# A change to a kernel

A Trainium2 kernel in raw Bass. Each change is traced through the code before it is run; then its result is given, and at the end why.

## The inputs

From the reference program:

~~~python
kernel_name = 'mk_xattn_ffn_d1_seqx_r4_51f25f'
~~~

The reference program's inputs, by name, type and shape:

~~~text
x: float32 [4, 512, 512]
itok_BxS_13_99985: int32 [4, 512]
ctx_2048: float32 [4, 512, 512]
L0_ffn_router_w: float32 [8, 512]
L0_ffn_wg: float32 [8, 512, 512]
L0_ffn_wu: float32 [8, 512, 512]
L0_ffn_wd: float32 [8, 512, 512]
~~~

## The kernel

This version passes the check below. Parts that the changes do not touch are left out, as marked.

~~~python
from contextlib import ExitStack
import concourse.bass as bass
from concourse import mybir
ALU = mybir.AluOpType
ACT = mybir.ActivationFunctionType
X = mybir.AxisListType.X
F32 = mybir.dt.float32
F32R = mybir.dt.float32r
BF16 = mybir.dt.bfloat16
F16 = mybir.dt.float16
I16 = mybir.dt.int16
I32 = mybir.dt.int32
# ... lines 13 to 19 left out
B1 = TILES + E1 - 1
B2 = TILES + E2 - 1
MATS = 3 * E2
# ... lines 23 to 28 left out
ROW = D + 8
RSTD, INV, SCALE, NEG, TOKEN, CUBE = range(D, D + 6)
BEYOND = 1.0e9
EARLY, EARLY_AFTER = 5, 14
# ... lines 33 to 35 left out
RING, ROWS = 5, 3
# ... lines 37 to 40 left out
EXTRA = (21, 22)
ORDER = [m for m in range(MATS) if m not in EXTRA]
ABOVE = 2
assert len(ORDER) == TICKS + ABOVE
X_MATRIX = 19
X_USERS = range(RING - 1, B1, RING)
SUM_PIECES = 4
EXTRA_CUTS = (0, 704, 1376, 2048)
SCALE_PIECES = len(EXTRA_CUTS) - 1
FIRST_PIECE = (3, 11)
EXTRA_SUMS = {FIRST_PIECE[i] + j: (i, j) for i in range(2) for j in range(SUM_PIECES)}
EXTRA_TOTAL = {FIRST_PIECE[i] + SUM_PIECES: i for i in range(2)}
EXTRA_MEAN = {FIRST_PIECE[i] + SUM_PIECES + 1: i for i in range(2)}
EXTRA_SCALES = {FIRST_PIECE[i] + SUM_PIECES + 1 + j: (i, j) for i in range(2) for j in range(SCALE_PIECES)}
EXTRA_CUT = {FIRST_PIECE[i] + SUM_PIECES + 1 + SCALE_PIECES: i for i in range(2)}
def moe_program(nc, x_in, tokens_in, ctx_in, router_in, weights_in, out):
    with ExitStack() as whole:
# ... lines 58 to 64 left out
        ternary = sb("ternary", [P, MATS * K * D], BF16)
# ... lines 66 to 71 left out
        row = [sb(f"row{i}", [P, ROW], F32) for i in range(ROWS)]
# ... lines 73 to 77 left out
        before = sb("before", [P, P], F32)
# ... lines 79 to 108 left out
        abs_sum = sb("abs_sum", [P, 2 * len(ORDER)], F32)
# ... lines 110 to 112 left out
        w_mean = sb("w_mean", [P, MATS], F32)
        w_scale = sb("w_scale", [P, MATS], F32)
# ... lines 115 to 118 left out
        ln2 = [sb(f"ln2_{i}", [P, 5], F32) for i in range(2)]
# ... lines 120 to 124 left out
        store_at = [sb(f"store_at{i}", [P, 1], I32) for i in range(ROWS)]
# ... lines 126 to 133 left out
        early_reached, late_reached = sb("early_reached", [P, E2 + 2], F32), sb("late_reached", [P, RUNS + 2], F32)
        early_delta, late_delta = sb("early_delta", [P, E2 + 2], F32), sb("late_delta", [P, RUNS + 2], F32)
        expert_step = sb("expert_step", [P, RUNS], F32)
        in_run = [sb(f"in_run{i}", [P, RUNS], F32) for i in range(2)]
        picked = [sb(f"picked{i}", [P, RUNS + 2], F32) for i in range(2)]
        slot_block = [sb(f"slot_block{i}", [P, 2], F32) for i in range(2)]
        base = [sb(f"base{i}", [P, 1], I32) for i in range(2)]
        expert2 = [sb(f"expert2_{i}", [P, 1], I32) for i in range(2)]
        bound = sb("bound", [P, E2], I32)
        gu_mean, gud_mean = sb("gu_mean", [P, RUNS], F32), sb("gud_mean", [P, RUNS], F32)
        slot_means = [sb(f"slot_means{i}", [P, 2], F32) for i in range(2)]
        spread = sb("spread", [P, 2 * B2], F32)
        by_slot = [sb("by_slot0", [P, 2 * EARLY], F32), sb("by_slot1", [P, 2 * (B2 - EARLY)], F32)]
        cap_scale, down_size = sb("cap_scale", [P, B2], F32), sb("down_size", [P, B2], F32)
        least_max = sb("least_max", [P, B2], F32)
        out_scale = sb("out_scale", [P, B2], F32)
        fac = [sb(f"fac{i}", [P, 3], F32) for i in range(2)]
        with ExitStack() as inner:
            stack.append(inner)
            h = sb("h", [P, D], F32)
            hT_lo = sb("hT_lo", [P, D], F32R)
            ctx_hi = sb("ctx_hi", [P, E1 * K * D], F32R)
            ctx_lo = sb("ctx_lo", [P, E1 * K * D], F32R)
            stack.pop()
        t8 = [sb(f"t8_{i}", [P, D], I16) for i in range(2)]
        qT = [sb(f"qT{i}", [P, D], BF16) for i in range(2)]
        relu, relu2 = sb("relu", [P, D], F32), sb("relu2", [P, D], F32)
        prod = [sb(f"prod{i}", [P, D], F32) for i in range(2)]
        r8 = sb("r8", [P, D], I16)
        rT = [sb(f"rT{i}", [P, D], BF16) for i in range(2)]
        late_rows = sb("late_rows", [P, (B2 - EARLY) * ROW], F32)
        def spare(matrix, n, dt):
            first = matrix * K * D
            return ternary[:, first:first + n].bitcast(dt)
        row_hot = spare(12, TILES * P, F16).rearrange("p (t r) -> p t r", t=TILES)
# ... lines 169 to 174 stand in the diff
        def staged_of(i):
            return staged_early[i - 2] if i in (2, 3) else staged[i % 2][:, :]
        assert EXTRA[1] == MATS - 2
        extra = ctx_raw[E1 - 1]
        def cols_of(slots, col, n=1):
            if slots[0] < EARLY:
                tile, first = staged[slots[0] // 3], slots[0] % 3
            else:
                tile, first = late_rows, slots[0] - EARLY
            if len(slots) == 1:
                return tile[:, first * ROW + col:first * ROW + col + n]
            three = tile[:, first * ROW:(first + len(slots)) * ROW].rearrange("p (s c) -> p s c", c=ROW)
            return three[:, :, col:col + n]
        hT_ps, pT_ps, x1T_ps, y_ps = bank[0], bank[1], bank[2], bank[3]
        a_ps = [bank[4], bank[5]]
        counts_ps, mean_ps, logits_ps = bank[6][:, 0:E2], bank[6], bank[7]
        tT_ps = bank[0][:, 0:D // 2].bitcast(BF16)
        g_ps, u_ps = [bank[4], bank[3]], [bank[1], bank[2]]
        rT_ps, d_ps = bank[7][:, 0:D // 2].bitcast(BF16), [bank[5], bank[6]]
        router_ps = bank[4][:, 0:E2]
        by_slot_ps = [bank[3][:, 0:2 * EARLY], bank[6][:, 256:256 + 2 * (B2 - EARLY)]]
        def down_bank(b):
            return {B2 - 2: u_ps[1], B2 - 1: g_ps[1]}.get(b, d_ps[b % 2])
        made, token_in, router_landed = sem("made"), sem("token_in"), sem("router_landed")
        iota_read, part_made = sem("iota_read"), sem("part_made")
        consts_ready = sem("consts_ready")
        ctx_in_sem = [sem(f"ctx_in{e}") for e in range(E1)]
        ctx_hi_ready, ctx_lo_ready = sem("ctx_hi_ready"), sem("ctx_lo_ready")
        router_sum_ready, router_mean_ready, centred = (
            sem(n) for n in ("router_sum_ready", "router_mean_ready", "centred"))
        sorting, sort_pe, placing = sem("sorting"), sem("sort_pe"), sem("placing")
        hot_ready, pool_hot_ready = sem("hot_ready"), sem("pool_hot_ready")
        flagged, blocks_hot_ready, pool_hi_ready = sem("flagged"), sem("blocks_hot_ready"), sem("pool_hi_ready")
        table_read, sorted1, experts1_ready, tables1_ready, gathering = (
# ... lines 209 to 213 left out
        dve_part, act_part, cut_ready = sem("dve_part"), sem("act_part"), sem("cut_ready")
# ... lines 215 to 229 left out
        row_out = [sem(f"row_out{i}") for i in range(ROWS)]
# ... lines 231 to 242 left out
        def landed(b):
            return 16 * (b // ROWS + 1)
        def group_of(s):
            return next(i for i, slots in enumerate(GROUPS) if s in slots)
        block = whole.enter_context(nc.Block())
        @block.sync
        def _(sp):
# ... lines 250 to 253 left out
            def load_weights(i):
                if i in (2, 3):
                    sp.dma_start(staged_of(i), weights_in[ORDER[i]]).then_inc(staged_early_in[i - 2], 16)
# ... lines 257 to 261 left out
                sp.dma_start(staged_of(i), weights_in[ORDER[i]]).then_inc(staged_in[i % 2], 16)
# ... lines 263 to 271 left out
            for i in range(4, len(ORDER)):
# ... lines 273 to 276 left out
                if i == FIRST_PIECE[0] + ABOVE + 1:
                    sp.wait_ge(ctx_lo_ready, E1)
                    sp.dma_start(extra, weights_in[EXTRA[0]]).then_inc(extra_in, 16)
                if i == FIRST_PIECE[1] + ABOVE + 1:
                    sp.wait_ge(extra_part, SCALE_PIECES)
                    sp.dma_start(extra, weights_in[EXTRA[1]]).then_inc(extra_in, 16)
# ... lines 283 to 286 left out
            for b in range(EARLY_AFTER - ROWS + 1, EARLY_AFTER + 1):
                sp.wait_ge(row_out[b % ROWS], landed(b))
            for s in range(EARLY):
                if s % 3 == 0:
                    sp.wait_ge(dve_part, len(ORDER) - 1 + s // 3)
                    sp.wait_ge(act_part, len(ORDER) - 1 + s // 3)
# ... lines 293 to 300 left out
            for b in range(B1 - ROWS, B1):
                sp.wait_ge(row_out[b % ROWS], landed(b))
# ... lines 303 to 312 left out
        def _(pool):
# ... lines 314 to 341 left out
            pool.memset(gud_mean[:, 2 * E2:], 1.0).then_inc(made, 1)
            for r in row:
                pool.memset(r[:, CUBE + 1:], 0.0).then_inc(made, 1)
            pool.wait_ge(iota_read, 1)
            pool.memset(part_of_block, 1.0 / P).then_inc(part_made, 1)
            pool.wait_ge(placing, 1)
            wide = [P, TILES, B1]
            for t in range(POOL_TILES):
                pool.tensor_scalar(row_hot[:, t, :], iota16[:, :], place_row[:, t:t + 1], None, ALU.is_equal)\
                    .then_inc(pool_hot_ready, 1)
                if t == 0:
                    pool.wait_ge(flagged, 1)
                    pool.tensor_tensor(block_hot, block_hot, token1[:, :, None].to_broadcast(wide), ALU.mult)\
                        .then_inc(blocks_hot_ready, 1)
            def gather(b):
                if not 0 <= b < B1:
                    return
                if b == RING - 1:
                    pool.wait_ge(ctx_lo_ready, 2)
                if b >= RING:
                    pool.wait_ge(x1_ready, b - RING + 1)
                pool.indirect_dma_start(x[b % RING], None, x_in,
                                        bass.IndirectOffsetOnAxis(ap=gather1[:, b:b + 1], axis=0),
                                        bounds_check=N - 1, oob_is_err=False).then_inc(x_in_sem[b % RING], 16)
            def high_halves(e):
                pool.wait_ge(ctx_lo_ready, e)
                pool.wait_ge(ctx_in_sem[e], 16)
                pool.tensor_copy(ctx_hi[:, e * K * D:(e + 1) * K * D], ctx_raw[e]).then_inc(pool_hi_ready, 1)
            def inverse_deviation(b):
                if not 0 <= b < B1:
                    return
                if b >= 2:
                    pool.wait_ge(p_ready, b - 1)
                pool.wait_ge(var_ready, b + 1)
                pool.tensor_tensor(rstd1[b % 2][:, :], var_eps[b % 2][:, :], half_powers[:, 0:1], ALU.pow)\
                    .then_inc(rstd1_ready, 1)
            def quantising(b):
                if not 0 <= b < B1:
                    return
                s, r = ln2[b % 2], row[b % ROWS]
                pool.wait_ge(squares_ready, b + 1)
                pool.tensor_scalar(s[:, 2:3], s[:, 1:2], 1e-10 / D, 1e-10 * EPS, ALU.mult, ALU.add).then_inc(norm2, 1)
                pool.tensor_copy(r[:, TOKEN:TOKEN + 1].bitcast(I32), gather1[:, b:b + 1]).then_inc(norm2, 1)
                pool.wait_ge(norm2, 7 * b + 1)
                pool.wait_ge(largest_ready, b + 1)
                pool.tensor_tensor(r[:, RSTD:INV + 1], s[:, 2:4], half_powers[:, :], ALU.pow).then_inc(norm2, 1)
                pool.wait_ge(norm2, 7 * b + 3)
                pool.tensor_scalar(r[:, SCALE:SCALE + 1], r[:, INV:INV + 1], r[:, RSTD:RSTD + 1], QMAX,
                                   ALU.min, ALU.mult).then_inc(norm2, 1)
                pool.tensor_scalar(s[:, 4:5], r[:, INV:INV + 1], s[:, 3:4], r[:, RSTD:RSTD + 1],
                                   ALU.mult, ALU.mult).then_inc(norm2, 1)
                pool.wait_ge(norm2, 7 * b + 5)
                pool.tensor_scalar(s[:, 4:5], s[:, 4:5], 1.0, 1.0 / QMAX, ALU.max, ALU.mult).then_inc(norm2, 1)
                pool.wait_ge(norm2, 7 * b + 6)
                pool.tensor_scalar(r[:, CUBE:CUBE + 1], s[:, 4:5], s[:, 4:5], s[:, 4:5],
                                   ALU.mult, ALU.mult).then_inc(norm2, 1)
            def place(b):
                if not 0 <= b < B1:
                    return
                if b >= ROWS:
                    pool.wait_ge(row_out[b % ROWS], landed(b - ROWS))
                pool.wait_ge(index_ready, b + 1)
                pool.tensor_scalar(store_at[b % ROWS][:, :], index_f[b % 2][:, :], pad1[:, b:b + 1], None, ALU.add)\
                    .then_inc(store_at_ready, 1)
            def store(b):
                if not 0 <= b < B1:
                    return
                pool.wait_ge(store_at_ready, b + 1)
                pool.wait_ge(norm2, 7 * b + 7)
                pool.indirect_dma_start(x1_rows, bass.IndirectOffsetOnAxis(ap=store_at[b % ROWS][:, :], axis=0),
                                        row[b % ROWS][:, :], None, bounds_check=SCRATCH_ROWS - 1, oob_is_err=False)\
                    .then_inc(row_out[b % ROWS], 16)
            pool.wait_ge(sorted1, 1)
            gather(0)
            pool.memset(fence[:, :1], 0.0).then_inc(gathering, 1)
            gather(1)
            pool.memset(fence[:, 1:2], 0.0).then_inc(gathering, 1)
            gather(2)
            inverse_deviation(0)
            gather(3)
            inverse_deviation(1)
            high_halves(2)
            gather(4)
            inverse_deviation(2)
            high_halves(3)
            inverse_deviation(3)
            pool.wait_ge(tables1_ready, 1)
            for t in range(TICKS):
                if t >= 2:
                    gather(t + 3)
                quantising(t - 2)
                place(t - 3)
                store(t - 3)
                if t >= 2:
                    inverse_deviation(t + 2)
            def factors_of(group):
                slots = list(GROUPS[group])
                few = slice(slots[0], slots[-1] + 1)
                late = slots[0] >= EARLY
                first, n = (EARLY, B2 - EARLY) if late else (0, EARLY)
                gu, gud = (by_slot[late][:, i * n + slots[0] - first:i * n + slots[-1] + 1 - first, None] for i in (0, 1))
                for s in slots:
                    pool.wait_ge(x1_in[s], 16)
                pool.wait_ge(by_slot_ready, late + 1)
                pool.tensor_tensor(cap_scale[:, few, None], cols_of(slots, CUBE), gu, ALU.mult).then_inc(sizes, 1)
                pool.tensor_tensor(down_size[:, few, None], cols_of(slots, CUBE), gud, ALU.mult).then_inc(sizes, 1)
                pool.wait_ge(sizes, SIZES * group + 1)
                pool.tensor_tensor(least_max[:, few], cap_scale[:, few], minus_one[:, few], ALU.pow).then_inc(sizes, 1)
            def output_scale(b):
                pool.wait_ge(sizes, SIZES * (group_of(b) + 1))
                pool.wait_ge(amax_ready, b + 1)
                pool.tensor_scalar(out_scale[:, b:b + 1], fac[b % 2][:, 0:1], least_max[:, b:b + 1],
                                   down_size[:, b:b + 1], ALU.max, ALU.mult).then_inc(out_scale_ready, 1)
            def scatter(b):
                pool.wait_ge(out_ready, b + 1)
                pool.indirect_dma_start(out, bass.IndirectOffsetOnAxis(ap=cols_of([b], TOKEN).bitcast(I32), axis=0),
                                        cols_of([b], 0, D), None, bounds_check=N - 1, oob_is_err=False)\
                    .then_inc(out_done, 16)
            place(B1 - 2)
            factors_of(0)
            quantising(B1 - 1)
            place(B1 - 1)
            store(B1 - 2)
            store(B1 - 1)
            for u in range(STEPS):
                if 0 <= u - 1 < B2:
                    output_scale(u - 1)
                if 0 <= u - 4 < B2:
                    scatter(u - 4)
                for group in range(1, len(GROUPS)):
                    if u == GROUPS[group][0] - 1:
                        factors_of(group)
            pool.wait_ge(out_done, 16 * B2)
        @block.scalar
        def _(act):
            act.preload_act_table(ACT.Silu)
            def high_halves(e):
                act.wait_ge(ctx_in_sem[e], 16)
                nc.scalar.activation(ctx_hi[:, e * K * D:(e + 1) * K * D], ctx_raw[e], ACT.Copy)\
                    .then_inc(ctx_hi_ready, 1)
            def sum_abs(i):
                if i >= len(ORDER):
                    return
                m = ORDER[i]
                if m == X_MATRIX:
                    act.wait_ge(x1_ready, X_USERS[-1] + 1)
                if m > EXTRA[1]:
                    act.wait_ge(extra_part, SCALE_PIECES * len(EXTRA))
                if i in (2, 3):
                    act.wait_ge(staged_early_in[i - 2], 16)
                else:
                    act.wait_ge(staged_in[i % 2], 16 * (i // 2 + (i < 2)))
                nc.scalar.activation(ternary[:, m * K * D:(m + 1) * K * D], staged_of(i), ACT.Abs,
                                     accum_out=abs_sum[:, 2 * i:2 * i + 1]).then_inc(abs_ready, 1)
            def scale_part(i):
                m = ORDER[i]
                act.wait_ge(w_scale_ready, i + 1)
                nc.scalar.activation(ternary[:, m * K * D + DVE_COLS:(m + 1) * K * D].bitcast(I16),
                                     staged_of(i)[:, DVE_COLS:], ACT.Copy, scale=w_scale[:, m:m + 1])\
                    .then_inc(act_part, 1)
            def sum_piece(x, j):
                n = K * D // SUM_PIECES
                act.wait_ge(extra_in, 16 * (x + 1))
                if x or j:
                    act.wait_ge(extra_abs_ready, SUM_PIECES * x + j)
                nc.scalar.activation(dump[:, :], extra[:, j * n:(j + 1) * n], ACT.Abs,
                                     accum_out=extra_sum[:, SUM_PIECES * x + j:SUM_PIECES * x + j + 1])\
                    .then_inc(extra_abs_ready, 1)
            def scale_piece(x, j):
                m, first, end = EXTRA[x], EXTRA_CUTS[j], EXTRA_CUTS[j + 1]
                act.wait_ge(extra_scale_ready, x + 1)
                if j == 0:
                    act.wait_ge(extra_abs_ready, SUM_PIECES * (x + 1))
                else:
                    act.wait_ge(extra_part, SCALE_PIECES * x + j)
                nc.scalar.activation(ternary[:, m * K * D + first:m * K * D + end].bitcast(I16),
                                     extra[:, first:end], ACT.Copy, scale=w_scale[:, m:m + 1])\
                    .then_inc(extra_part, 1)
# ... lines 520 to 524 left out
            def square(b):
# ... lines 526 to 530 left out
                nc.scalar.activation(squares[:, :], row[b % ROWS][:, 0:D], ACT.Square,
                                     bias=row[b % ROWS][:, NEG:NEG + 1],
                                     accum_out=ln2[b % 2][:, 1:2]).then_inc(squares_ready, 1)
# ... lines 534 to 576 left out
            def evict_rT(b):
                if not 0 <= b < B2:
                    return
                act.wait_ge(rT_ps_ready, b + 1)
                if b >= 2:
                    act.wait_ge(d_ready, b - 1)
                nc.scalar.activation(rT[b % 2][:, :], rT_ps.bitcast(I16), ACT.Copy).then_inc(rT_ready, 1)
            def copy_by_slot(late):
                act.wait_ge(blocks_ready, late + 1)
                nc.scalar.activation(by_slot[late][:, :], by_slot_ps[late], ACT.Copy).then_inc(by_slot_ready, 1)
            def quantise_prod(b):
                if not 0 <= b < B2:
                    return
                act.wait_ge(r_scale_ready, b + 1)
                if b >= 1:
                    act.wait_ge(rT_ps_ready, b)
                nc.scalar.activation(r8[:, :], prod[b % 2][:, :], ACT.Copy, scale=fac[b % 2][:, 2:3])\
                    .then_inc(r8_ready, 1)
            high_halves(0)
            sum_abs(0)
            high_halves(1)
            sum_abs(1)
            scale_part(0)
            evict_hT(0)
            scale_part(1)
            silu(0)
            evict_hT(1)
            evict_pT(0)
            sum_abs(2)
            silu(1)
            evict_hT(2)
            scale_part(2)
            sum_abs(3)
            for t in range(2, TICKS):
                evict_pT(t - 1)
# ... lines 612 to 631 stand in the diff
            evict_tT(1)
            copy_by_slot(0)
            relu_square(0)
            evict_tT(2)
            relu_square(1)
            quantise_prod(0)
            evict_tT(3)
            for u in range(2, STEPS):
                relu_square(u)
                if u > 2:
                    evict_tT(u + 1)
                if u == 3:
                    copy_by_slot(1)
                evict_rT(u - 2)
                quantise_prod(u - 1)
        @block.vector
        def _(dve):
            chain = sem("chain")
            count = [0]
            def link(ins):
                count[0] += 1
                ins.then_inc(chain, 1)
                dve.wait_ge(chain, count[0])
            dve.wait_ge(made, 2)
            dve.tensor_copy(iota[:, :], iota_i[:, :])
            dve.tensor_copy(iota16[:, :], iota_i[:, :]).then_inc(iota_read, 1)
            dve.tensor_copy(token1[:, :], token1_i[:, :])
            dve.memset(at_least[:, 0:TILES], 1.0)
            dve.memset(at_least[:, E1 * TILES:], 0.0)
            dve.wait_ge(token_in, 16)
            for e in range(1, E1):
                last = dve.tensor_scalar(at_least[:, e * TILES:(e + 1) * TILES], token_ids[:, :],
                                         float(e * ID_STEP), None, ALU.is_ge)
            link(last)
            link(dve.tensor_tensor(member[:, :], at_least[:, 0:E1 * TILES], at_least[:, TILES:], ALU.subtract))
            m3 = member[:, :].rearrange("p (e t) -> p e t", e=E1)
            blocks, blocks_sum, excess, excess_sum, start, lift, per_expert = (small[:, i, :] for i in range(7))
            blocks = blocks.bitcast(I32)
            count_ps = bank[7][:, 256:256 + E1]
# ... lines 671 to 727 left out
            def low_half(e, part):
                first = part * K * D // 2
                cols = slice(e * K * D + first, e * K * D + first + K * D // 2)
                if part == 0:
                    dve.wait_ge(*((ctx_hi_ready, e + 1) if e < 2 else (pool_hi_ready, e - 1)))
                ins = dve.tensor_tensor(ctx_lo[:, cols], ctx_raw[e][:, first:first + K * D // 2],
                                        ctx_hi[:, cols].bitcast(F32), ALU.subtract)
                if part == 1:
                    ins.then_inc(ctx_lo_ready, 1)
            def mean_of(i):
                m = ORDER[i]
                dve.wait_ge(mean_ready, i + 1)
                dve.tensor_scalar(w_mean[:, m:m + 1], mean_ps[:, 64 + 2 * i:65 + 2 * i], 1.0 / (D * D), EPS,
                                  ALU.mult, ALU.max).then_inc(w_mean_ready, 1)
            def scale_of(i):
                m = ORDER[i]
                dve.wait_ge(w_mean_ready, i + 1)
                dve.reciprocal(w_scale[:, m:m + 1], w_mean[:, m:m + 1]).then_inc(w_scale_ready, 1)
            def scale_part(i):
                m = ORDER[i]
                dve.wait_ge(w_scale_ready, i + 1)
                dve.tensor_scalar(ternary[:, m * K * D:m * K * D + DVE_COLS].bitcast(I16),
                                  staged_of(i)[:, 0:DVE_COLS], w_scale[:, m:m + 1], None, ALU.mult)\
                    .then_inc(dve_part, 1)
            def limit(m):
                cols = slice(m * K * D, (m + 1) * K * D)
                dve.tensor_scalar(ternary[:, cols], ternary[:, cols].bitcast(I16), 1.0, -1.0, ALU.min, ALU.max)\
                    .then_inc(cut_ready, 1)
            def cut(i):
                dve.wait_ge(dve_part, i + 1)
                dve.wait_ge(act_part, i + 1)
                limit(ORDER[i])
# ... lines 760 to 763 left out
            def extra_mean(x, i):
                m = EXTRA[x]
                dve.tensor_scalar(w_mean[:, m:m + 1], mean_ps[:, 65 + 2 * i:66 + 2 * i], 1.0 / (D * D), EPS,
                                  ALU.mult, ALU.max).then_inc(extra_mean_ready, 1)
            def extra_scale(x):
                m = EXTRA[x]
                dve.wait_ge(extra_mean_ready, x + 1)
                dve.reciprocal(w_scale[:, m:m + 1], w_mean[:, m:m + 1]).then_inc(extra_scale_ready, 1)
            def extra_cut(x):
                dve.wait_ge(extra_part, SCALE_PIECES * (x + 1))
                limit(EXTRA[x])
# ... lines 775 to 798 left out
            def hT_rest(b):
                if not 0 <= b < B1:
                    return
                dve.wait_ge(hT_hi_ready, b + 1)
                dve.tensor_tensor(hT_lo[:, :], hT_ps[:, :], hT_hi[:, :].bitcast(F32), ALU.subtract)\
                    .then_inc(hT_lo_ready, 1)
# ... lines 805 to 818 left out
            def residual(b):
# ... lines 820 to 824 left out
                if b >= ROWS:
                    dve.wait_ge(row_out[b % ROWS], landed(b - ROWS))
                dve.scalar_tensor_tensor(row[b % ROWS][:, 0:D], y_ps[:, :], 1.0, x[b % RING], ALU.mult,
                                         ALU.add, accum_out=ln2[b % 2][:, 0:1]).then_inc(x1_ready, 1)
            def negative_mean(b):
# ... lines 830 to 832 left out
                dve.tensor_scalar(row[b % ROWS][:, NEG:NEG + 1], ln2[b % 2][:, 0:1], -1.0 / D, None, ALU.mult)\
                    .then_inc(mean2_ready, 1)
            def largest(b):
                if not 0 <= b < B1:
                    return
                dve.wait_ge(squares_ready, b + 1)
                dve.tensor_scalar(squares[:, :], squares[:, :], 0.0, 1e-37, ALU.max, ALU.max,
                                  accum_out=ln2[b % 2][:, 3:4]).then_inc(largest_ready, 1)
# ... lines 841 to 904 left out
            def early_slots():
                dve.wait_ge(counted, EARLY_AFTER + 1)
# ... lines 907 to 943 left out
            def mean_products():
# ... lines 945 to 948 left out
                dve.wait_ge(w_mean_ready, len(ORDER))
                dve.wait_ge(extra_mean_ready, len(EXTRA))
# ... lines 951 to 1005 left out
            mean_of(0)
            scale_of(0)
            low_half(0, 0)
            moments_of(0)
            aggregate(0)
            normalise(0)
            variance(0)
            mean_of(1)
            scale_of(1)
            low_half(0, 1)
            hT_rest(0)
            low_half(1, 0)
            moments_of(1)
            aggregate(1)
            normalise(1)
            variance(1)
            scale_part(0)
            gate(0)
            hT_rest(1)
            low_half(1, 1)
            scale_part(1)
            pT_rest(0)
            moments_of(2)
            aggregate(2)
            normalise(2)
            variance(2)
            low_half(2, 0)
            gate(1)
            mean_of(2)
            scale_of(2)
            hT_rest(2)
            low_half(2, 1)
            scale_part(2)
            moments_of(3)
            aggregate(3)
            variance(3)
            early, factors = early_slots(), mean_products()
            for t in range(2, TICKS):
                interlude = {EARLY_AFTER + 4: early, B1: factors}.get(t, iter(()))
                residual(t - 2)
                top_logits(t - 3)
                negative_mean(t - 2)
                if t == B1:
                    mean_of(t + ABOVE)
                next(interlude, None)
                choice(t - 3)
                if t == B1:
                    scale_of(t + ABOVE)
                next(interlude, None)
                one_hot(t - 3)
                next(interlude, None)
                pT_rest(t - 1)
                next(interlude, None)
                normalise(t + 1)
# ... lines 1060 to 1073 stand in the diff
                if t < B1:
                    mean_of(t + ABOVE)
                    if t in EXTRA_MEAN:
                        extra_mean(EXTRA_MEAN[t], t + ABOVE)
                    scale_of(t + ABOVE)
                    if t in EXTRA_MEAN:
                        extra_scale(EXTRA_MEAN[t])
                    scale_part(t + ABOVE)
# ... lines 1082 to 1116 stand in the diff
            quantise(2)
            product_of(0)
            row_index(B1 - 1)
            largest_product(0)
            product_scale(0)
            quantise(3)
            late = late_slots()
            next(late)
            product_of(1)
            for u in range(2, STEPS):
                next(late, None)
                next(late, None)
                if u > 2:
                    quantise(u + 1)
                next(late, None)
                next(late, None)
                largest_product(u - 1)
                next(late, None)
                product_scale(u - 1)
                next(late, None)
                next(late, None)
                output(u - 4)
                product_of(u)
        @block.tensor
        def _(pe):
            pe.wait_ge(made, 6)
            pe.wait_ge(sorting, 1)
            width = E1 * TILES
            pe.matmul(bank[7][:, 0:width], before[:, :], member[:, :], start=True, stop=False)
            pe.matmul(bank[7][:, 0:width], ones[:, :], earlier[:, :], start=False, stop=True)
            pe.wait_ge(part_made, 1)
            pe.matmul(bank[7][:, 256:256 + E1], part_of_block, small[:, 6, :], start=True,
                      stop=True).then_inc(sort_pe, 1)
            pe.wait_ge(router_sum_ready, 1)
            pe.matmul(router_ps, ones[:, :], router_sum[:, :], start=True, stop=True).then_inc(router_mean_ready, 1)
            pe.wait_ge(blocks_hot_ready, 1)
            for i in range(TILES - POOL_TILES):
                if i == TILES - POOL_TILES - 1:
                    for t in range(POOL_TILES):
# ... lines 1156 to 1186 left out
            def sum_mean(i):
                t = i - ABOVE
                n = 2 if t in EXTRA_MEAN else 1
                pe.wait_ge(abs_ready, i + 1)
                if n == 2:
                    pe.wait_ge(extra_total_ready, EXTRA_MEAN[t] + 1)
                if i >= 1:
                    pe.wait_ge(w_mean_ready, i)
                pe.matmul(mean_ps[:, 64 + 2 * i:64 + 2 * i + n], ones[:, :], abs_sum[:, 2 * i:2 * i + n],
                          start=False, stop=True, skip_group_check=True).then_inc(mean_ready, 1)
# ... lines 1197 to 1232 left out
            def transpose_x1(b):
# ... lines 1234 to 1238 left out
                transpose1(x1T_ps, row[b % ROWS]).then_inc(x1T_ready, 1)
# ... lines 1240 to 1249 left out
            def rank(b):
# ... lines 1251 to 1253 left out
                if b > EARLY_AFTER:
# ... lines 1255 to 1268 left out
            def product2(ps, left, e, kind):
                for k in range(K):
                    last = pe.matmul(ps[:, :], left[:, k * P:(k + 1) * P],
                                     ternary[:, bass.ds(e * (3 * K * D) + (kind * K + k) * D, D)],
                                     start=(k == 0), stop=(k == K - 1))
                return last
            ffn_expert = {}
            def load_ffn_expert(b):
                if not 0 <= b < B2:
                    return
                if b in (0, EARLY):
                    pe.wait_ge(experts2_ready, 1 if b < EARLY else 2)
                ffn_expert[b] = pe.value_load(expert2[b >= EARLY][b:b + 1, 0:1], min_val=0, max_val=E2 - 1)
            def spread_means(late):
                if late:
                    pe.wait_ge(counts_read, 2)
                else:
                    pe.wait_ge(x1_ready, B1)
                pe.wait_ge(spread_ready, late + 1)
                n = 2 * (B2 - EARLY) if late else 2 * EARLY
                pe.matmul(by_slot_ps[late], ones[:, :], spread[:, 0:n], start=True, stop=True).then_inc(blocks_ready, 1)
            def transpose_q(b):
                if not 0 <= b < B2:
                    return
                pe.wait_ge(t8_ready, b + 1)
                if b >= 1:
                    pe.wait_ge(qT_ready, b)
                else:
                    pe.wait_ge(hT_lo_ready, B1)
                transpose2(tT_ps, t8[b % 2]).then_inc(tT_ready, 1)
            def gate_product(b):
                if not 0 <= b < B2:
                    return
                pe.wait_ge(qT_ready, b + 1)
# ... lines 1303 to 1309 stand in the diff
                product2(g_ps[b % 2], qT[b % 2], ffn_expert[b], 0).then_inc(g_ready, 1)
            def up_product(b):
                if not 0 <= b < B2:
                    return
# ... lines 1314 to 1319 stand in the diff
                product2(u_ps[b % 2], qT[b % 2], ffn_expert[b], 1).then_inc(u_ready, 1)
            def transpose_r(b):
                if not 0 <= b < B2:
                    return
                pe.wait_ge(r8_ready, b + 1)
                if b >= 1:
                    pe.wait_ge(rT_ready, b)
                else:
                    pe.wait_ge(choice_ready, B1)
                transpose2(rT_ps, r8).then_inc(rT_ps_ready, 1)
            def down_product(b):
                if not 0 <= b < B2:
# ... lines 1332 to 1337 stand in the diff
                elif b < B2 - 2:
                    pe.wait_ge(out_ready, b - 1)
                elif b == B2 - 2:
                    pe.wait_ge(prod_ready, B2 - 1)
                else:
                    pe.wait_ge(relu_ready, B2 - 1)
                product2(down_bank(b), rT[b % 2], ffn_expert[b], 2).then_inc(d_ready, 1)
            def warm_up(n):
                for _ in range(n):
                    pe.matmul(bank[3][:, :], iota16[:, :], iota16[:, None, :].to_broadcast([P, K, P]),
                              start=True, stop=True)
            sum_mean(0)
            pe.wait_ge(experts1_ready, 1)
            load_expert(0)
            warm_up(WARM_UP[0])
            sum_mean(1)
            warm_up(WARM_UP[1])
            transpose_h(0)
            warm_up(WARM_UP[2])
            first_product(0)
            load_expert(1)
            transpose_h(1)
            transpose_p(0)
            first_product(1)
            load_expert(2)
            transpose_h(2)
            sum_mean(2)
            second_product(0)
            for t in range(2, TICKS):
                transpose_p(t - 1)
                if t == B1:
                    sum_mean(t + ABOVE)
                first_product(t)
                load_expert(t + 1)
                if t == 2:
                    sum_mean(3)
                rank(t - 3)
                transpose_x1(t - 2)
                transpose_h(t + 1)
                if t < B1:
                    sum_mean(t + ABOVE)
                second_product(t - 1)
                if t == B1:
                    transpose_q(0)
                    load_ffn_expert(0)
                logits(t - 2)
                count_in(t - 3)
            transpose_x1(B1 - 1)
            gate_product(0)
            rank(B1 - 2)
            transpose_q(1)
            spread_means(0)
            logits(B1 - 1)
            count_in(B1 - 2)
            up_product(0)
            load_ffn_expert(1)
            rank(B1 - 1)
            gate_product(1)
            transpose_q(2)
            count_in(B1 - 1)
            up_product(1)
            load_ffn_expert(2)
            gate_product(2)
            transpose_q(3)
            up_product(2)
            load_ffn_expert(3)
            transpose_r(0)
            for u in range(3, B2):
                gate_product(u)
                up_product(u)
                load_ffn_expert(u + 1)
                transpose_q(u + 1)
                if u == 3:
                    spread_means(1)
                transpose_r(u - 2)
                down_product(u - 3)
            transpose_r(B2 - 2)
            down_product(B2 - 3)
            down_product(B2 - 2)
            transpose_r(B2 - 1)
            down_product(B2 - 1)
def kernel(x, itok_BxS_13_99985, ctx_2048, L0_ffn_router_w, L0_ffn_wg, L0_ffn_wu, L0_ffn_wd):
    import numpy as np
    import concourse.bacc as bacc
# ... lines 1422 to 1427 left out
    arrays = {
# ... lines 1429 to 1432 left out
        "weight_chunks": chunked(np.stack([wg, wu, wd], axis=1).reshape(MATS, D, D)),
# ... lines 1434 to 1441 left out
~~~

## The check

Each version is built for the chip and then run in the instruction-level simulator with its race detector on. The run must end, and the outputs must be finite and agree with the reference within bounds. A version can fail by a data race, a semaphore race, a deadlock, NaN or inf, wrong values, a read of memory that it has not written, or a refusal by the build. The simulator fills memory that was never written with NaN and refuses most reads of bytes that still belong to an earlier tile. The race detector takes semaphore waits and drains, with what follows from them, as order. Queue order serves between TensorE's matmuls and transposes, except in the row-tile case below; on another engine it does not order a compute instruction's write after an earlier compute instruction's read, whatever the distance. It also counts as data races, when nothing orders them, two engines on one PSUM bank and 32-partition quadrant, reads included; two matmuls from different row tiles of one tiling mode into one bank and quadrant; and two Pool instructions in which different Q7 cores both read or both write the same 16 partitions, the cores being counted from each operand's start partition. A wait on an engine's compute instruction covers its earlier compute instructions. Most reads of SBUF or PSUM bytes last written under another tensor's name are refused, padding included.

## Change 1, to the kernel above

~~~diff
--- before.py
+++ after.py
@@ -169,6 +169,7 @@
         block_hot = spare(13, TILES * B1, F16).rearrange("p (t b) -> p t b", t=TILES)
         ones_wide = spare(14, 2 * E1 * TILES, F32)
         ctx_raw = [spare(16 + 2 * e, 2 * K * D, F32) for e in range(E1)]
+        assert EXTRA[1] % 3 == 1 and ORDER[-1] % 3 == 2
         staged_early = [spare(8, 2 * K * D, F32), spare(10, 2 * K * D, F32)]
         x.append(spare(X_MATRIX, 2 * D, F32))
         assert ORDER[X_MATRIX] == X_MATRIX and (B1 - 1) % RING < RING - 1 and X_USERS[-1] + 2 < X_MATRIX - ABOVE
@@ -612,20 +613,24 @@
                 if t == 2:
                     sum_abs(2 + ABOVE)
                 square(t - 2)
-                if t == B1:
-                    scale_part(t + ABOVE)
                 silu(t)
                 evict_x1T(t - 2)
                 evict_hT(t + 1)
                 if t == 2:
                     scale_part(3)
-                if t < B1:
+                if t == B1 - 1:
+                    sum_abs(t + 1 + ABOVE)
                     scale_part(t + ABOVE)
-                if t in EXTRA_SCALES:
-                    scale_piece(*EXTRA_SCALES[t])
-                sum_abs(t + 1 + ABOVE)
-                if t in EXTRA_SUMS:
-                    sum_piece(*EXTRA_SUMS[t])
+                elif t == B1:
+                    scale_piece(*EXTRA_SCALES[B1 - 1])
+                    scale_part(t + ABOVE)
+                else:
+                    scale_part(t + ABOVE)
+                    if t in EXTRA_SCALES:
+                        scale_piece(*EXTRA_SCALES[t])
+                    sum_abs(t + 1 + ABOVE)
+                    if t in EXTRA_SUMS:
+                        sum_piece(*EXTRA_SUMS[t])
             evict_tT(0)
             square(B1 - 1)
             evict_x1T(B1 - 1)
@@ -1060,14 +1065,16 @@
                 if t == 2:
                     mean_of(3)
                     scale_of(3)
+                    low_half(3, 0)
                 next(interlude, None)
+                largest(t - 2)
                 if t == B1:
                     quantise(0)
-                largest(t - 2)
                 next(interlude, None)
                 if t == 2:
                     scale_part(3)
                 if t == B1:
+                    cut(t + ABOVE - 1)
                     scale_part(t + ABOVE)
                 next(interlude, None)
                 gate(t)
@@ -1082,35 +1089,36 @@
                 next(interlude, None)
                 row_index(t - 3)
                 next(interlude, None)
+                hT_rest(t + 1)
+                next(interlude, None)
                 moments_of(t + 2)
-                next(interlude, None)
-                hT_rest(t + 1)
                 next(interlude, None)
                 aggregate(t + 2)
                 variance(t + 2)
                 for _ in interlude:
                     pass
                 if t == 2:
-                    low_half(3, 0)
                     low_half(3, 1)
                 if 5 <= t < 9:
                     cut(t - 5)
                 if t in EXTRA_TOTAL:
                     extra_total(EXTRA_TOTAL[t], t + 1 + ABOVE)
-                if t in EXTRA_CUT:
+                if t in EXTRA_CUT and t < B1:
                     extra_cut(EXTRA_CUT[t])
                 if 2 < t <= B1 - 2:
                     cut(t + ABOVE - 1)
-                if t >= B1 - 2:
+                if t == B1 - 2:
                     cut(t + ABOVE)
             residual(B1 - 1)
             negative_mean(B1 - 1)
             quantise(1)
+            extra_cut(EXTRA_CUT[B1])
             top_logits(B1 - 2)
             choice(B1 - 2)
             one_hot(B1 - 2)
             largest(B1 - 1)
             row_index(B1 - 2)
+            cut(len(ORDER) - 1)
             top_logits(B1 - 1)
             choice(B1 - 1)
             one_hot(B1 - 1)
@@ -1303,7 +1311,7 @@
                 if b >= 2:
                     pe.wait_ge(relu_ready, b - 1)
                 if b == 0:
-                    pe.wait_ge(cut_ready, MATS)
+                    pe.wait_ge(cut_ready, MATS - 2)
                     pe.wait_ge(p_ready, B1)
                 if b == 1:
                     pe.wait_ge(by_slot_ready, 1)
@@ -1314,6 +1322,7 @@
                 if b >= 2:
                     pe.wait_ge(prod_ready, b - 1)
                 if b == 0:
+                    pe.wait_ge(cut_ready, MATS - 1)
                     pe.wait_ge(pT_lo_ready, B1)
                 if b == 1:
                     pe.wait_ge(x1T_copied, B1)
@@ -1332,6 +1341,7 @@
                     return
                 pe.wait_ge(rT_ready, b + 1)
                 if b == 0:
+                    pe.wait_ge(cut_ready, MATS)
                     pe.wait_ge(p_ready, B1 - 1)
                 elif b == 1:
                     pe.wait_ge(by_slot_ready, 2)
~~~

### Trace

1. The diff, hunk by hunk:
   - Declarations: a Python assert on `EXTRA[1] % 3` and `ORDER[-1] % 3`.
   - ScalarE tick loop: reorders `scale_part`, `scale_piece` and `sum_abs` for t = B1-1 and B1. It touches `ternary`, `staged`, `extra`, `abs_sum`, `extra_part`, `act_part`, `abs_ready`.
   - VectorE tick loop, first part: `low_half(3, 0)` moves earlier, `largest` goes before `quantise(0)`, and `cut(t + ABOVE - 1)` is added at t = B1.
   - VectorE tick loop, second part: `hT_rest` goes before `moments_of`; `extra_cut` is restricted to t < B1; the `cut` at t >= B1-2 becomes t == B1-2. After the loop, `extra_cut(EXTRA_CUT[B1])` and `cut(len(ORDER) - 1)` are added.
   - TensorE: `gate_product(0)` waits `cut_ready` >= MATS-2, `up_product(0)` >= MATS-1, `down_product(0)` >= MATS.

2. Constants. `assert EXTRA[1] == MATS - 2` gives MATS = 24, so E2 = 8. `ORDER` is 0..20 followed by 23, length 22, and `len(ORDER) == TICKS + ABOVE` gives TICKS = 20. The key `EXTRA_CUT[B1]` must be 11 or 19, and EARLY_AFTER = 14 lies below B1, so B1 = 19. With SUM_PIECES = 4 and SCALE_PIECES = 3: `EXTRA_SUMS` has ticks 3..6 and 11..14, `EXTRA_TOTAL` 7 and 15, `EXTRA_MEAN` 8 and 16, `EXTRA_SCALES` 8, 9, 10 for x = 0 and 16, 17, 18 for x = 1, `EXTRA_CUT` 11 and 19.

3. Does the new assert hold? 22 % 3 = 1 and 23 % 3 = 2. It holds. `EXTRA_SCALES[B1 - 1]` is key 18, value (1, 2), so it exists.

4. ScalarE, first and middle ticks. At t = 2 the else branch runs `scale_part(4)` and `sum_abs(5)`; 2 is in neither table. At t = 8: `scale_part(10)`, `scale_piece(0, 0)`, `sum_abs(11)`, the old order. At t = 16: `scale_part(18)`, `scale_piece(1, 0)`, `sum_abs(19)`. At t = 17: `scale_part(19)`, `scale_piece(1, 1)`, `sum_abs(20)`, where m = 20 is not above 22. These ticks keep their order.

5. ScalarE at t = 18, the branch `if t == B1 - 1`. It runs `sum_abs(t + 1 + ABOVE)` = `sum_abs(21)` and then `scale_part(20)`. No `scale_piece` stands there: (1, 2) has moved to t = 19. Does `sum_abs(21)` depend on it? Here m = ORDER[21] = 23, and the function says `if m > EXTRA[1]: act.wait_ge(extra_part, SCALE_PIECES * len(EXTRA))`. Since 23 > 22, the wait is for `extra_part` >= 6. No hunk alters those lines.

6. What has `extra_part` reached by then? Its printed increment is the `.then_inc(extra_part, 1)` in `scale_piece`, a ScalarE instruction. Issued before t = 18: (0,0), (0,1), (0,2) at ticks 8, 9, 10, and (1,0), (1,1) at 16, 17. That makes 5. The sixth is `scale_piece(*EXTRA_SCALES[B1 - 1])` at t = 19, behind the wait in the same ScalarE stream.

7. Could an unseen line supply the sixth? Some ScalarE and VectorE lines are left out. The printed counts leave no room for it: `scale_piece(x, j)` with j > 0 waits `SCALE_PIECES * x + j`, meaning precisely the earlier pieces, and both the `extra_cut` wait of `SCALE_PIECES * (x + 1)` and the SP wait of SCALE_PIECES before loading `EXTRA[1]` into `extra` treat three increments per matrix as completion. An additional increment elsewhere would break these meanings. The value remains 5.

8. Is the wait merely bookkeeping? `extra = ctx_raw[E1 - 1]` starts at matrix 16 + 2*3 = 22 and spans 2*K*D bf16 columns, matrices 22 and 23. fp32 columns 1024..2047 of `extra` lie in matrix 23. `scale_piece(1, 2)` reads 1376..2047 there, and `sum_abs(21)` writes its Abs output over matrix 23. The wait guards real bytes; the new order asks for the overwrite before the read, and the guard blocks it.

9. Does the block close on itself? ScalarE stands at `sum_abs(21)` in t = 18. The Trainium skill's overview gives each engine its own instruction stream and program counter, so the wait holds back the later ScalarE instructions, `scale_piece(1, 2)` among them. `scale_part(20)` is also behind it, so `act_part` never reaches 21. VectorE at t = 19 issues `cut(20)`, which needs `act_part` >= 21, and stalls. TensorE's `sum_mean(21)` waits `abs_ready` >= 22 and gets 21. Nothing outside ScalarE can free it.

10. VectorE `cut` order. At t = 17: `cut(18)`, `cut(19)`. At t = 18: none. At t = 19: `cut(20)`. After the loop: `extra_cut(1)` for m = 22 and `cut(21)` for m = 23. The total is still 24.

11. TensorE thresholds against that order. MATS-2 = 22 covers everything but matrices 22 and 23; gate products use m % 3 = 0, so they are covered. `up_product(0)` at 23 adds matrix 22, an up matrix. `down_product(0)` at 24 adds 23, a down matrix. Consistent, had the increments arrived.

12. `low_half(3, 0)` at its new place waits `pool_hi_ready` >= 2, made by Pool's `high_halves(3)`, which needs `ctx_lo_ready` >= 3 from `low_half(2, 1)`, issued before the loop. That pair has no cycle. `largest(17)` before `quantise(0)` still waits `squares_ready` >= 18, and ScalarE's `square(17)` at t = 19 lies behind the stall too. `hT_rest` keeps its `hT_hi_ready` wait.

13. Weighing. The printed reorderings on VectorE and TensorE show no fault met sooner. The self-wait on ScalarE at t = 18 is certain on every schedule: `extra_part` is 5, the wait wants 6, and the sixth increment is queued behind it. The forecast is a deadlock.

Verdict before the run: it deadlocks (chance of passing: 3 in 100).

### Result

The version deadlocked.

~~~text
DeadlockException: Deadlock detected!
simulate(): machine quiescent with 8 timeline(s) still parked — deadlock:
  Core 0: ACT waits for an instruction of its own.
  Core 0: ACT is stuck at I-1768 (EventSemaphore, just before kernel.py:495): extra_part (Sem144) is 5 and must be >= 6. ACT I-1782 (Activation, kernel.py:518) would add 1, but comes 9 instructions after this wait, on the same engine.
  Core 0: PL is stuck at I-1103 (TensorScalarPtr, kernel.py:384): squares_ready (Sem168) is 17 and must be >= 18. ACT I-1776 (Activation, kernel.py:532) would add 1, but comes 5 instructions after I-1768, where ACT is stuck; 1 more instruction would add to it.
  Core 0: PE is stuck at I-5476 (EventSemaphore, just before kernel.py:1203): abs_ready (Sem132) is 21 and must be >= 22. ACT I-1769 (Activation, kernel.py:495) would add 1, but comes 1 instruction after I-1768, where ACT is stuck.
  Core 0: DVE is stuck at I-3047 (TensorScalarPtr, kernel.py:745): mean_ready (Sem133) is 21 and must be >= 22. PE I-5477 (Matmult, kernel.py:1203) would add 1, but comes 1 instruction after I-5476, where PE is stuck.
  Core 0: SP is stuck at I-130 (TensorLoad, kernel.py:285): act_part (Sem137) is 20 and must be >= 21. ACT I-1771 (Activation, kernel.py:500) would add 1, but comes 2 instructions after I-1768, where ACT is stuck; 1 more instruction would add to it.
~~~

## Why change 1 failed

Another version passed the same check. Against the failing version (the hunks that bear on the fault; 6 others are left out):

~~~diff
--- before.py
+++ after.py
@@ -618,23 +626,19 @@
                 evict_hT(t + 1)
                 if t == 2:
                     scale_part(3)
-                if t == B1 - 1:
-                    sum_abs(t + 1 + ABOVE)
+                if t < B1:
                     scale_part(t + ABOVE)
-                elif t == B1:
-                    scale_piece(*EXTRA_SCALES[B1 - 1])
-                    scale_part(t + ABOVE)
-                else:
-                    scale_part(t + ABOVE)
-                    if t in EXTRA_SCALES:
-                        scale_piece(*EXTRA_SCALES[t])
-                    sum_abs(t + 1 + ABOVE)
-                    if t in EXTRA_SUMS:
-                        sum_piece(*EXTRA_SUMS[t])
+                if t in EXTRA_SCALES:
+                    scale_piece(*EXTRA_SCALES[t])
+                if t != B1 - 1:
+                    sum_abs(min(t, B1 - 1) + 1 + ABOVE)
+                if t in EXTRA_SUMS:
+                    sum_piece(*EXTRA_SUMS[t])
             evict_tT(0)
             square(B1 - 1)
             evict_x1T(B1 - 1)
             evict_tT(1)
+            scale_part(B1 + ABOVE)
             copy_by_slot(0)
             relu_square(0)
             evict_tT(2)
@@ -1046,16 +1050,12 @@
             variance(3)
             early, factors = early_slots(), mean_products()
             for t in range(2, TICKS):
-                interlude = {EARLY_AFTER + 4: early, B1: factors}.get(t, iter(()))
+                interlude = early if t == EARLY_AFTER + 4 else iter(())
                 residual(t - 2)
                 top_logits(t - 3)
                 negative_mean(t - 2)
-                if t == B1:
-                    mean_of(t + ABOVE)
                 next(interlude, None)
                 choice(t - 3)
-                if t == B1:
-                    scale_of(t + ABOVE)
                 next(interlude, None)
                 one_hot(t - 3)
                 next(interlude, None)
@@ -1073,9 +1073,6 @@
                 next(interlude, None)
                 if t == 2:
                     scale_part(3)
-                if t == B1:
-                    cut(t + ABOVE - 1)
-                    scale_part(t + ABOVE)
                 next(interlude, None)
                 gate(t)
                 if t < B1:
@@ -1375,8 +1378,6 @@
             second_product(0)
             for t in range(2, TICKS):
                 transpose_p(t - 1)
-                if t == B1:
-                    sum_mean(t + ABOVE)
                 first_product(t)
                 load_expert(t + 1)
                 if t == 2:
@@ -1392,6 +1393,7 @@
                     load_ffn_expert(0)
                 logits(t - 2)
                 count_in(t - 3)
+            sum_mean(B1 + ABOVE)
             transpose_x1(B1 - 1)
             gate_product(0)
             rank(B1 - 2)
~~~

The ScalarE hunk of change 1 causes it. At t = 18 (`if t == B1 - 1`) it issues `sum_abs(21)`. Since `ORDER[21]` is 23 and `EXTRA[1]` is 22, that call waits `extra_part` >= `SCALE_PIECES * len(EXTRA)` = 6. Three pieces of matrix 21 and two of matrix 22 have been issued, so the value is 5. The sixth increment, from `scale_piece(*EXTRA_SCALES[B1 - 1])`, stands at t = 19 behind the wait: I-1782 behind I-1768.

The other engines queue behind this. PE lacks `abs_ready` 22, DVE `mean_ready` 22, Pool `squares_ready` 18 and SP `act_part` 21.

The deciding rule is in the code and the message: an engine cannot pass a wait whose only remaining increment comes later in its own stream. The repair issues `scale_piece` at t = 18, skips `sum_abs` there by `if t != B1 - 1`, and runs `sum_abs(min(t, B1 - 1) + 1 + ABOVE)`, again index 21, at t = 19. `sum_mean` of 21 and ScalarE's `scale_part` of 21 move after the tick loops. VectorE's `mean_of`, `scale_of` and `scale_part` of 21 leave the places shown in the tick loop; their new places are not printed. This cures the order; the guard stays.

A chip would hang too: the debugging page names unsatisfiable semaphore waits as a usual cause of hangs. The guard also protects real bytes, because `extra` spans matrices 22 and 23.

The trace in hindsight. Steps 5 and 6 decided it: the wait wants 6 and only 5 increments precede it on ScalarE, as the message prints.

Step 9 is false in one place: "VectorE at t = 19 issues `cut(20)`, which needs `act_part` >= 21, and stalls". In that tick `mean_of(21)` comes earlier, and DVE stops there with `mean_ready` 21 of 22; `cut(20)` is not reached. The message shows `act_part` 20 of 21 holding SP instead. The step's `abs_ready` figures, 21 against 22, are right.

Step 7 argued about left-out lines from the printed counts; the value 5 in the message settles that doubt. Step 2 leaned on an unprinted B1, and 19 fits the message. The new TensorE thresholds of step 11 for `gate_product(0)` and `up_product(0)` were not run to completion.

To carry over. When a change moves a call ahead of another on the same engine, evaluate each conditional wait inside the moved call at its new loop index, and count the increments that this engine has already issued before it.
